# Key transposition for the attention state done on the fp16 high and low parts, with query projection and query split moved earlier in the block schedule

A Trainium2 kernel in raw Bass, reviewed for correctness before it was run.

## The reference

~~~python
import numpy as np
import jax
import jax.numpy as jnp
def _softmax(x, axis=-1):
    return jax.nn.softmax(x, axis=axis)
def _gelu(x):
    return jax.nn.gelu(x, approximate=True)
def _silu(x):
    return jax.nn.silu(x)
def _sigmoid(x):
    return jax.nn.sigmoid(x)
def _layernorm(x, axis=-1, eps=1e-05):
    m = jnp.mean(x, axis=axis, keepdims=True)
    v = jnp.var(x, axis=axis, keepdims=True)
    return (x - m) / jnp.sqrt(v + eps)
def _scatter_add(tgt, idx, src, axis=0):
    return tgt.at[idx].add(src)
def _segment_sum(src, seg, n):
    return jax.ops.segment_sum(src, seg, n)
kernel_name = 'mk_macaron_d1_jaxref_r4_5dcc6d'
def setup_inputs(seed: int=0):
    np.random.seed(seed)
    _w = jnp.asarray
    def _L0_attn_setup():
        import jax, jax.numpy as jnp
        import numpy as np
        B, T, D, H = (2, 512, 256, 16)
        HD = D // H
        key = jax.random.key(seed)
        ks = jax.random.split(key, 9)
        s = 1.0 / np.sqrt(D)
        return {'x': jax.random.normal(ks[0], (B, T, D), dtype=jnp.float32), 'Wq': jax.random.uniform(ks[1], (D, D), minval=-s, maxval=s, dtype=jnp.float32), 'bq': jax.random.uniform(ks[2], (D,), minval=-s, maxval=s, dtype=jnp.float32), 'Wk': jax.random.uniform(ks[3], (D, D), minval=-s, maxval=s, dtype=jnp.float32), 'bk': jax.random.uniform(ks[4], (D,), minval=-s, maxval=s, dtype=jnp.float32), 'Wv': jax.random.uniform(ks[5], (D, D), minval=-s, maxval=s, dtype=jnp.float32), 'bv': jax.random.uniform(ks[6], (D,), minval=-s, maxval=s, dtype=jnp.float32), 'Wo': jax.random.uniform(ks[7], (D, D), minval=-s, maxval=s, dtype=jnp.float32), 'bo': jax.random.uniform(ks[8], (D,), minval=-s, maxval=s, dtype=jnp.float32)}
    _L0_attn_in = _L0_attn_setup()
    def _L0_ffn_setup():
        import jax, jax.numpy as jnp
        import numpy as np
        EPS_LN = 1e-05
        EPS_GATE = 1e-08
        def layer_norm(x, gamma, beta):
            mu = jnp.mean(x, axis=-1, keepdims=True)
            var = jnp.mean(jnp.square(x - mu), axis=-1, keepdims=True)
            return (x - mu) * jax.lax.rsqrt(var + EPS_LN) * gamma + beta
        key = jax.random.key(seed)
        ks = jax.random.split(key, 8)
        B, S, D, E, H = (4, 1024, 256, 4, 512)
        s_in = 1.0 / np.sqrt(D)
        s_h = 1.0 / np.sqrt(H)
        return {'h': jax.random.normal(ks[0], (B, S, D), dtype=jnp.float32), 'router_w': jax.random.uniform(ks[1], (E, D), jnp.float32, -s_in, s_in), 'rn_g': jnp.ones((D,), jnp.float32), 'rn_b': jnp.zeros((D,), jnp.float32), 'w1': jax.random.uniform(ks[2], (E, D, H), jnp.float32, -s_in, s_in), 'ln_g': jnp.ones((E, H), jnp.float32), 'ln_b': jnp.zeros((E, H), jnp.float32), 'w2': jax.random.uniform(ks[3], (E, H, D), jnp.float32, -s_h, s_h), 'on_g': jnp.ones((D,), jnp.float32), 'on_b': jnp.zeros((D,), jnp.float32)}
    _L0_ffn_in = _L0_ffn_setup()
    _d = {'L0_attn_x': _L0_attn_in['x'], 'L0_attn_Wq': _L0_attn_in['Wq'], 'L0_attn_bq': _L0_attn_in['bq'], 'L0_attn_Wk': _L0_attn_in['Wk'], 'L0_attn_bk': _L0_attn_in['bk'], 'L0_attn_Wv': _L0_attn_in['Wv'], 'L0_attn_bv': _L0_attn_in['bv'], 'L0_attn_Wo': _L0_attn_in['Wo'], 'L0_attn_bo': _L0_attn_in['bo'], 'L0_ffn_router_w': _L0_ffn_in['router_w'], 'L0_ffn_rn_g': _L0_ffn_in['rn_g'], 'L0_ffn_rn_b': _L0_ffn_in['rn_b'], 'L0_ffn_w1': _L0_ffn_in['w1'], 'L0_ffn_ln_g': _L0_ffn_in['ln_g'], 'L0_ffn_ln_b': _L0_ffn_in['ln_b'], 'L0_ffn_w2': _L0_ffn_in['w2'], 'L0_ffn_on_g': _L0_ffn_in['on_g'], 'L0_ffn_on_b': _L0_ffn_in['on_b']}
    _x0 = _d['L0_attn_x']
    _d['L0_attn_x'] = jax.random.normal(jax.random.fold_in(jax.random.key(seed), 1), (2, 2048, 256), dtype=_x0.dtype)
    del _x0
    return _d
def reference(L0_attn_x, L0_attn_Wq, L0_attn_bq, L0_attn_Wk, L0_attn_bk, L0_attn_Wv, L0_attn_bv, L0_attn_Wo, L0_attn_bo, L0_ffn_router_w, L0_ffn_rn_g, L0_ffn_rn_b, L0_ffn_w1, L0_ffn_ln_g, L0_ffn_ln_b, L0_ffn_w2, L0_ffn_on_g, L0_ffn_on_b):
    def _L0_attn_ref(x, Wq, bq, Wk, bk, Wv, bv, Wo, bo):
        import jax, jax.numpy as jnp
        import numpy as np
        B, T, D, H = (2, 512, 256, 16)
        HD = D // H
        b, t, d = x.shape
        def split_heads(y):
            return y.reshape(b, t, H, HD).transpose(0, 2, 1, 3)
        Q = split_heads(x @ Wq.T + bq)
        K = split_heads(x @ Wk.T + bk)
        V = split_heads(x @ Wv.T + bv)
        Z = jnp.einsum('bhsp,bhsn->bhspn', V, K)
        Z_cum = jnp.cumsum(Z, axis=2)
        Y = jnp.einsum('bhtn,bhtpn->bhtp', Q, Z_cum)
        Y = Y.transpose(0, 2, 1, 3).reshape(b, t, d)
        return Y @ Wo.T + bo
    def _L0_ffn_ref(h, router_w, rn_g, rn_b, w1, ln_g, ln_b, w2, on_g, on_b):
        import jax, jax.numpy as jnp
        import numpy as np
        EPS_LN = 1e-05
        EPS_GATE = 1e-08
        def layer_norm(x, gamma, beta):
            mu = jnp.mean(x, axis=-1, keepdims=True)
            var = jnp.mean(jnp.square(x - mu), axis=-1, keepdims=True)
            return (x - mu) * jax.lax.rsqrt(var + EPS_LN) * gamma + beta
        D = h.shape[-1]
        h_norm = layer_norm(h, rn_g, rn_b)
        g = jax.nn.softmax(jnp.einsum('bsd,ed->bse', h_norm, router_w), axis=-1)
        top2_w, top2_idx = jax.lax.top_k(g, 2)
        top2_w = top2_w / (jnp.sum(top2_w, axis=-1, keepdims=True) + EPS_GATE)
        hid = jnp.einsum('bsd,edh->bseh', h, w1)
        hid = jax.nn.relu(layer_norm(hid, ln_g, ln_b))
        expert_out = jnp.einsum('bseh,ehd->bsed', hid, w2)
        idx = jnp.broadcast_to(top2_idx[..., None], top2_idx.shape + (D,))
        top2_out = jnp.take_along_axis(expert_out, idx, axis=-2)
        out = jnp.sum(top2_out * top2_w[..., None], axis=-2)
        return layer_norm(out, on_g, on_b)
    x = L0_attn_x
    x = x + 0.5 * _L0_ffn_ref(_layernorm(x, axis=-1), L0_ffn_router_w, L0_ffn_rn_g, L0_ffn_rn_b, L0_ffn_w1, L0_ffn_ln_g, L0_ffn_ln_b, L0_ffn_w2, L0_ffn_on_g, L0_ffn_on_b)
    x = x + _L0_attn_ref(_layernorm(x, axis=-1), L0_attn_Wq, L0_attn_bq, L0_attn_Wk, L0_attn_bk, L0_attn_Wv, L0_attn_bv, L0_attn_Wo, L0_attn_bo)
    x = x + 0.5 * _L0_ffn_ref(_layernorm(x, axis=-1), L0_ffn_router_w, L0_ffn_rn_g, L0_ffn_rn_b, L0_ffn_w1, L0_ffn_ln_g, L0_ffn_ln_b, L0_ffn_w2, L0_ffn_on_g, L0_ffn_on_b)
    return x
_drawn_inputs = setup_inputs
def setup_inputs(seed=0):
    import zlib
    import numpy as np
    out = dict(_drawn_inputs(seed))
    spreads = {'L0_ffn_rn_g': (1.0, 0.2),
     'L0_ffn_rn_b': (0.0, 0.1),
     'L0_ffn_ln_g': (1.0, 0.2),
     'L0_ffn_ln_b': (0.0, 0.1),
     'L0_ffn_on_g': (1.0, 0.2),
     'L0_ffn_on_b': (0.0, 0.1)}
    factors = {'L0_attn_bo': 64.0}
    for name, (base, spread) in spreads.items():
        noise = np.random.default_rng([zlib.crc32(name.encode()), seed]).standard_normal(out[name].shape)
        drawn = base * np.exp(spread * noise) if base else spread * noise
        out[name] = jnp.asarray(drawn.astype(out[name].dtype))
    for name, factor in factors.items():
        out[name] = (out[name] * factor).astype(out[name].dtype)
    return out
~~~

## The kernel before

This version passed the check below.

Parts that the change does not touch are left out, as marked.

~~~python
from contextlib import ExitStack
import concourse.bass as bass
from concourse import mybir
ALU = mybir.AluOpType
ACT = mybir.ActivationFunctionType
AX = mybir.AxisListType
F32 = mybir.dt.float32
F16 = mybir.dt.float16
U32 = mybir.dt.uint32
I32 = mybir.dt.int32
RMAX = bass.bass_isa.ReduceOp.max
P = 128
EPS = 1e-5
EPS_GATE = 1e-8
EXPONENT = 0x7F800000
TINY = 2.0 ** -40
TINY_ATT = 2.0 ** -16
S_SHIFT = 2.0 ** -19
STD_SHIFT = 64.0
ROUND = 2.0 ** 23
def macaron_kernel(nc, x, Wq, bq, Wk, bk, Wv, bv, Wo, bo, router_w, rn_g, rn_b, w1, ln_g, ln_b, w2, on_g, on_b, out):
    NB, T, D = x.shape
    E, _, H = w1.shape
    NT = NB * T // P
    KC = D // P
    HC = H // P
    TB = 4
    BT = TB * P
    NBLK = NT // TB
    HD = 16
    HPC = P // HD
    CH = P // 2
    NX = 16 * HPC
    GT = 16
    GQ = GT // TB
    TO = 8
    GO = GT // TO
    S2 = 2 * P
    NJ = GT + E - 1
    NP = 2 * NJ
    REG = GT * P + S2
    AHEAD = 5
    R_HS, R_HT, R_SD, R_Y, R_C = 3, 5, 5, 4, 3
    x_t = x.rearrange("b (n p) d -> p (b n) d", p=P)
    out_t = out.rearrange("b (n p) d -> p (b n) d", p=P)
    slots_in = [nc.dram_tensor(f"slots_in{b}", (E * REG, 2 * D), F16).ap() for b in range(2)]
    w2_kept = nc.dram_tensor("w2_kept", (P, 2 * HC * E * D), F16).ap()
    slots_out = [nc.dram_tensor(f"slots_out{b}", (NJ * S2, D), F32).ap() for b in range(2)]
    with ExitStack() as ctx:
        def sb(name, shape, dt=F32):
            return ctx.enter_context(nc.sbuf_tensor(name, shape, dt))
        def sem(name):
            return ctx.enter_context(nc.semaphore(name))
        banks = ctx.enter_context(nc.psum_tensor("banks", [P, 8, 512], F32))
        bank = [banks[:, i] for i in range(8)]
        X = sb("X", [P, NT, D])
# ... lines 57 to 188 left out
        choice = sb("choice", [P, 1024])
        def part(k, shape):
            names = "abcd"[:len(shape)]
            n = 1
# ... lines 193 to 280 left out
        ROUTED = (0, 2, 3, 5, 6, 8, 10, 11, 13, 14, 16)
        OCTET_AT = (5, 10)
        C_AT = 1
        OFFSET_AT = 14
# ... lines 285 to 314 left out
        ROW_AT = 8
        LOGITS_IN = [ROW_AT + 3 + TO * (o + 1) - 1 for o in range(GO)]
        MOVES = (2, 3)
# ... lines 318 to 333 left out
        def _(sp):
# ... lines 335 to 364 left out
            def load_slots(p):
                G, J = group(p)
# ... lines 367 to 381 left out
            def store_slots(p, k):
                G, J = group(p)
                S = 2 * p + k
# ... lines 385 to 416 left out
            def expand(c):
# ... lines 418 to 420 left out
                for j in range(HPC):
                    rows = slice(j * HD, (j + 1) * HD)
                    sp.dma_start(qx[rows, c % 2, j], qp[rows, :, :, cols]).then_inc(a_qx[c % 2], 16)
            def turn_row(i):
                sp.wait_ge(r_hl, i + 1)
# ... lines 426 to 445 left out
        def _(pool):
# ... lines 447 to 612 left out
            def key_low(n):
                wait(pool, a_kh, n + 1)
                pool.tensor_tensor(kp[:, n % 2, :, 1], kf, kp[:, n % 2, :, 0], ALU.subtract).then_inc(a_kl, 1)
            def score_low(c, m):
                wait(pool, a_sh, KC * c + (m + 1))
                wait(pool, a_y, c - 1)
                pool.tensor_tensor(shl[:, c % 2, 1, m], sm[:, m], shl[:, c % 2, 0, m], ALU.subtract).then_inc(a_sl, 1)
            def attention():
                add_bias(0)
# ... lines 622 to 649 left out
        def _(dve):
# ... lines 651 to 674 left out
            def row_low(i):
                dve.wait_ge(r_hh, i + 1)
                dve.tensor_tensor(rows_of(i)[:, 1], h_of(i), rows_of(i)[:, 0], ALU.subtract).then_inc(r_hl, 1)
            def logits(O):
                ts = slice(O % GO * TO, (O % GO + 1) * TO)
# ... lines 680 to 688 left out
                dve.tensor_tensor(lgd[:, :, :], lgc[:, :, :], lmax[:, :].unsqueeze(2).to_broadcast([P, TO, E]),
                                  ALU.subtract).then_inc(r_lgd, 1)
            def choose(O):
                ts = slice(O % GO * TO, (O % GO + 1) * TO)
# ... lines 693 to 785 left out
            def std_parts(p):
# ... lines 787 to 790 left out
                dve.scalar_tensor_tensor(out=s12[:, p % 2, 1], in0=sd, scalar=1.0 / STD_SHIFT,
                                         in1=s12[:, p % 2, 0], op0=ALU.mult, op1=ALU.subtract).then_inc(b_s12, 1)
            def relu_low(p, k):
                dve.wait_ge(b_Rh, 2 * p + k + 1)
                ms = slice(2 * k, 2 * k + 2)
                dve.scalar_tensor_tensor(out=Rl[:, p % 2, ms].rearrange("p m t -> p (m t)"), in0=bank[k][:, :],
                                         scalar=0.0, in1=Rh[:, p % 2, ms].rearrange("p m t -> p (m t)"),
                                         op0=ALU.max, op1=ALU.subtract).then_inc(b_Rl, 1)
            def add_offset(Q):
                dve.wait_ge(r_hh, TB * (Q + 1))
# ... lines 801 to 803 left out
            def token_sum(i):
                r, b = i % R_C, i % 2
                G = i // GT
# ... lines 807 to 824 left out
            def max_row(k):
                dve.wait_ge(p_mt, k + 1)
                step(dve.tensor_reduce(mxr[:, k:k + 1], max_bank(k)[0:4, 0:P], AX.X, ALU.max))
                dve.tensor_scalar(mxd[:, k, :], identf[0:4, 0:4], mxr[:, k:k + 1], None, ALU.mult).then_inc(p_md, 1)
            def max_everywhere(k):
                dve.wait_ge(p_mb, k + 1)
# ... lines 831 to 838 left out
            def weights():
# ... lines 840 to 846 left out
                def router_weights():
# ... lines 848 to 863 left out
                    dve.scalar_tensor_tensor(out=routw[:, :, E:2 * E], in0=rwg[:, :, :], scalar=qr,
                                             in1=routw[:, :, 0:E], op0=ALU.mult, op1=ALU.subtract).then_inc(p_rw, 1)
                    dve.wait_ge(p_rt, 2)
                    dve.tensor_copy(routc[:, :], bank[7][:, 2 * P:2 * P + E]).then_inc(p_rc, 1)
                def centre(e):
# ... lines 869 to 872 left out
                    dve.tensor_tensor(w1r[:, e], w1r[:, e], w128[:, e].unsqueeze(1).to_broadcast([P, KC, H]),
                                      ALU.subtract).then_inc(p_ws, 1)
                    dve.wait_ge(p_ws, e + 1)
                    step(dve.tensor_reduce(rsum[:, ks], w1r[:, e], AX.X, ALU.add))
# ... lines 877 to 913 left out
                def w1_low(c, m):
                    dve.wait_ge(p_w1h, HC * c + m + 1)
                    dve.tensor_tensor(w1l[c][m][:, :, :], w1r[:, :, c, m * P:(m + 1) * P], w1h[c][m][:, :, :],
                                      ALU.subtract).then_inc(p_w1l, 1)
                def w2_low(k):
                    dve.wait_ge(p_w2h, k + 1)
                    dve.scalar_tensor_tensor(out=w2l[k][:, :, :], in0=w2r[:, :, k, :], scalar=q2, in1=w2h[k][:, :, :],
                                             op0=ALU.mult, op1=ALU.subtract).then_inc(p_w2l, 1)
                def output_scale():
                    dve.wait_ge(l_w2, 16 * 2)
# ... lines 924 to 1055 left out
            def last_outs(k):
                ts = range(TB * k, TB * (k + 1))
                for t in ts:
                    last = dve.scalar_tensor_tensor(out=yA3[:, t], in0=yA3[:, t], scalar=amv3[:, t, 0:1], in1=ong[:, :],
                                                    op0=ALU.subtract, op1=ALU.mult)
                step(last)
                dve.wait_ge(c_rs, 3 * GT + k + 1)
# ... lines 1063 to 1087 left out
            def hT_low(n):
                for c in range(KC):
                    wait(dve, s_hTh, KC * n + (c + 1))
                    dve.tensor_tensor(hTl[:, c, :], bank[6 + c][:, :], hTh[:, c, :],
                                      ALU.subtract).then_inc(s_hTl, 1)
            def attention_maxima():
                dve.wait_ge(l_att, 16 * 11)
# ... lines 1095 to 1110 left out
                step(dve.tensor_scalar(sc[:, 6:7], qi[:, 5:6], qi[:, 5:6], None, ALU.mult))
                dve.tensor_scalar(iys, sc[:, 6:7], qi[:, 5:6], 1.0 / S_SHIFT, ALU.mult, ALU.mult)
                dve.tensor_scalar(bqk[:, :, :], bqk[:, :, :], sa, None, ALU.mult)
                dve.tensor_scalar(bvB[:, :], bvB[:, :], sa, None, ALU.mult).then_inc(p_q, 1)
            def weight_low(k):
                dve.wait_ge(a_wh, k + 1)
                dve.scalar_tensor_tensor(out=wTl[:, k].rearrange("p c n -> p (c n)"), in0=bank[6 + k % 2][:, :],
                                         scalar=qa, in1=wTh[:, k].rearrange("p c n -> p (c n)"),
                                         op0=ALU.mult, op1=ALU.subtract).then_inc(a_wl, 1)
            def query_low(n):
                wait(dve, a_qh, n + 1)
                for b in range(2):
                    wait(dve, a_qx[b], NX * 2 * n)
                for c in range(KC):
                    high, low = (qp[:, c, b].rearrange("p (a t) -> p a t", t=CH) for b in range(2))
                    last = dve.tensor_tensor(low, qf[n % 2][c][:, :, 0], high, ALU.subtract)
                last.then_inc(a_qp, 1)
            def ktok_low(n):
                for j in range(2):
                    wait(dve, a_kth, 2 * n + (j + 1))
                    rows = slice(2 * j, 2 * j + 2)
                    dve.tensor_tensor(ktok[:, n % 2, 1, rows].rearrange("p t d -> p (t d)"), bank[6 + j][:, :],
                                      ktok[:, n % 2, 0, rows].rearrange("p t d -> p (t d)"),
                                      ALU.subtract).then_inc(a_ktl, 1)
            def values(n):
                wait(dve, a_kt, 2 * n + 2)
                wait(dve, a_kl, n + 1)
                for j in range(2):
                    wait(dve, a_v, 2 * n + (j + 1))
                    dve.scalar_tensor_tensor(out=vf[:, 2 * j:2 * j + 2],
                                             in0=bank[6 + j][:, :].rearrange("p (t d) -> p t d", t=2), scalar=aev,
                                             in1=bvB[:, :].unsqueeze(1).to_broadcast([P, 2, D]),
                                             op0=ALU.mult, op1=ALU.add).then_inc(a_vf, 1)
            def value_low(n):
                wait(dve, a_vh, n + 1)
                dve.tensor_tensor(vtok[:, n % 2, 1], vf, vtok[:, n % 2, 0], ALU.subtract).then_inc(a_vl, 1)
            def mask_scores(c, m):
                wait(dve, a_s, KC * c + (m + 1))
                wait(dve, a_sl, KC * (c - 1) + (m + 1))
                dve.scalar_tensor_tensor(out=sm[:, m], in0=bank[m][:, :].rearrange("p (j t) -> p j t", t=CH),
                                         scalar=S_SHIFT, in1=causal[:, :].unsqueeze(1).to_broadcast([P, HPC, CH]),
                                         op0=ALU.mult, op1=ALU.mult).then_inc(a_sm, 1)
# ... lines 1153 to 1165 left out
            def attention():
                query_low(0)
                ktok_low(0)
                values(0)
# ... lines 1170 to 1174 left out
                for c in range(NT):
                    n, t = c // TB, c % TB
                    more, next_block = c + 1 < NT, n + 1 < NBLK
                    if more:
                        mask_scores(c + 1, 0)
                    if t == 0 and next_block:
                        hT_low(n + 1)
                    if c > 0:
                        wait(dve, a_wo, c)
                        if octet_in(c, 0) is not None:
                            logits(octet_in(c, 0))
                        if octet_in(c, 2) is not None:
                            place(octet_in(c, 2))
                        update_x(c - 1)
                    if more:
                        mask_scores(c + 1, 1)
                        state(c + 1, 0)
                    if t == 2 and next_block:
                        query_low(n + 1)
                        ktok_low(n + 1)
                    if t == 3 and next_block:
                        value_low(n + 1)
                    if t == 0 and n + 2 < NBLK:
                        x_stats(n + 2)
                    if leaving(c - 3) is not None:
                        token_out(leaving(c - 3))
                    if leaving(c - 1) is not None:
                        token_sum(leaving(c - 1))
                    if quad_in(c - 2) is not None:
                        quad_factors(quad_in(c - 2))
                    if row_in(c - 1) is not None:
                        row_low(row_in(c - 1))
                    if quad_in(c) is not None:
                        quad_norm(quad_in(c))
                    if octet_in(c, 1) is not None:
                        choose(octet_in(c, 1))
                    if c == LOGITS_IN[-1] + 2:
                        tables(2)
                    if c == LOGITS_IN[-1] + 4:
                        positions(2)
                        gates(2)
                    if more:
                        state(c + 1, 1)
                    if t == 2 and next_block:
                        values(n + 1)
                update_x(NT - 1)
            mixture(0)
            attention()
            mixture(1)
        @block.scalar
        def _(act):
            act.dma_start(rw[:, :], router_w).then_inc(l_rw, 16)
            for d, v in ((rngc, rn_g), (rnbc, rn_b)):
                act.dma_start(d[:, :], v.rearrange("(c p) -> p c", p=P), allow_slow_non_contiguous=True).then_inc(l_rw, 16)
            for d, v in ((gamx, ln_g), (betx, ln_b)):
                act.dma_start(d[:, :], v.rearrange("e n -> (e n)").rearrange("(p k) -> p k", p=P)).then_inc(l_bet, 16)
            act.dma_start(gamB[:, :, :].rearrange("p e n -> p (e n)"),
                          ln_g.rearrange("(a e) n -> a (e n)", a=1).to_broadcast([P, E * H])).then_inc(l_gam, 16)
            def row(i):
                Q, t, G = i // TB, i % GT, i // GT
                b, k = Q % GQ, i % TB
                act.wait_ge(r_nr, Q + 1)
# ... lines 1237 to 1246 left out
            def row_T(i):
                act.wait_ge(r_T, turned(i) + 1)
                wait(act, r_L, i - 3)
                act.activation(hTa[:, i % 4].rearrange("p c t -> p (c t)"), token_bank(i)[:, 0:D].bitcast(F16),
                               ACT.Copy).then_inc(r_hT, 1)
            def exps(O):
                ts = slice(O % GO * TO, (O % GO + 1) * TO)
                act.wait_ge(r_lgd, O + 1)
                act.activation(ex[:, ts], lgd[:, :, :], ACT.Exp).then_inc(r_ex, 1)
            def std_row(p):
                act.wait_ge(b_sdT, p + 1)
                act.activation(hT[0:1, p % R_HT, 1::2, :],
                               bank[4][0:1, D:2 * D].bitcast(F16).rearrange("p (k t) -> p k t", k=2),
                               ACT.Copy).then_inc(b_sdr, 1)
            def relu_high(p, k):
                act.wait_ge(b_A, 2 * p + k + 1)
# ... lines 1263 to 1265 left out
            def scale_out(p, k):
                S = 2 * p + k
                act.wait_ge(b_O, S + 1)
                act.wait_ge(b_sd, p + 1)
                wait(act, st_y[S % R_Y], 16 * (S // R_Y))
                act.activation(ysb[:, S % R_Y], bank[2 + k][:, 0:D], ACT.Copy,
                               scale=stds[:, p % R_SD, k, 1:2]).then_inc(b_Y, 1)
            def first_weighted(i):
# ... lines 1274 to 1277 left out
                yA, yB, acc = out_of(i)
                act.activation(acc[:, r], yA[:, r], ACT.Copy,
                               scale=gate[:, G % 2, 0, i % GT:i % GT + 1]).then_inc(c_ya, 1)
            def last_weighted(t):
                act.wait_ge(g_y3[t // TB], 32 * TB)
                act.wait_ge(r_gate, 4)
                act.activation(yA3[:, t], yA3[:, t], ACT.Copy, scale=gate[:, 1, 0, t:t + 1]).then_inc(c_ya, 1)
            def tokens(lo, hi):
                for i in range(lo, hi):
# ... lines 1287 to 1290 left out
            def weights():
# ... lines 1292 to 1296 left out
                def w1T_copy(e):
                    for b in range(2):
# ... lines 1299 to 1301 left out
                        act.activation(w1T[:, e % 2, 2 * b:2 * b + 2, :].rearrange("p c n -> p (c n)"),
                                       bank[(2 * e + b) % 3][:, :], ACT.Copy).then_inc(p_wtc, 1)
                def gram_high(e):
                    act.wait_ge(p_g, e + 1)
                    for c in range(KC):
                        last = act.activation(gramh[c][:, e, :], bank[4 + e % 2][:, c * D:(c + 1) * D], ACT.Copy,
                                              scale=gscale)
                    last.then_inc(p_gh, 1)
                def w1_high(c, m):
                    act.wait_ge(p_w1g, E)
                    act.activation(w1h[c][m][:, :, :], w1r[:, :, c, m * P:(m + 1) * P], ACT.Copy).then_inc(p_w1h, 1)
                def w2_high(k):
                    act.wait_ge(p_q, 2)
                    act.activation(w2h[k][:, :, :], w2r[:, :, k, :], ACT.Copy, scale=q2).then_inc(p_w2h, 1)
                tokens(0, 4)
                centre(0)
# ... lines 1318 to 1328 left out
                act.wait_ge(p_q, 1)
                act.activation(gamB[:, :, :], gamB[:, :, :], ACT.Copy, scale=q1).then_inc(p_gam, 1)
                gram_high(0)
                exps(1)
# ... lines 1333 to 1392 left out
            def keys_ahead():
                for o in range(GO):
                    act.wait_ge(sc_h[o], 32 * TO * 2)
                qk_copy(0, 1, [kf[:, c] for c in range(KC)])
                key_high(0)
            def h_rows(n, tiles):
# ... lines 1399 to 1406 left out
            def hT_high(n):
                for c in range(KC):
                    wait(act, s_T, KC * n + (c + 1))
                    if c == 0:
                        wait(act, a_v, 2 * n)
                    act.activation(hTh[:, c, :], bank[6 + c][:, :], ACT.Copy).then_inc(s_hTh, 1)
            def weight_high(k):
                act.wait_ge(a_w, k + 1)
                act.wait_ge(p_q, 3)
                src = bank[6 + k % 2][:, :]
                if k < 3:
                    act.activation(wTh[:, k].rearrange("p c n -> p (c n)"), src, ACT.Copy, scale=qa).then_inc(a_wh, 1)
                else:
                    act.activation(woT[:, :, :].rearrange("p c n -> p (c n)"), src, ACT.Copy).then_inc(a_wh, 1)
            def qk_copy(n, k, dst):
                if k == 1:
                    wait(act, a_vl, n)
                for c in range(KC):
                    wait(act, a_qk, 4 * n + (2 * (1 - k) + c + 1))
                    src = bank[6 + c][:, :]
                    if k == 0:
                        src = src.rearrange("p (a t) -> p a t", t=CH).unsqueeze(2).to_broadcast([P, 2 * TB, 2, CH])
                    act.activation(dst[c], src, ACT.Identity, bias=bqk[:, k, c:c + 1], scale=aev).then_inc(a_qf, 1)
            def query_high(n):
                for b in range(2):
                    wait(act, a_qx[b], NX * 2 * n)
                wait(act, a_qf, 4 * n + 4)
                for c in range(KC):
                    last = act.activation(qp[:, c, 0].rearrange("p (a t) -> p a t", t=CH), qf[n % 2][c][:, :, 0],
                                          ACT.Copy)
                last.then_inc(a_qh, 1)
            def key_high(n):
                wait(act, a_qf, 4 * n + 2)
                act.activation(kp[:, n % 2, :, 0], kf, ACT.Copy).then_inc(a_kh, 1)
            def ktok_high(n):
                for j in range(2):
                    wait(act, a_kt, 2 * n + (j + 1))
                    act.activation(ktok[:, n % 2, 0, 2 * j:2 * j + 2].rearrange("p t d -> p (t d)"),
                                   bank[6 + j][:, :], ACT.Copy).then_inc(a_kth, 1)
            def value_high(n):
                wait(act, a_vf, 2 * n + 2)
                act.activation(vtok[:, n % 2, 0], vf, ACT.Copy).then_inc(a_vh, 1)
            def score_high(c, m):
                wait(act, a_sm, KC * c + (m + 1))
                wait(act, a_y, c - 1)
                act.activation(shl[:, c % 2, 0, m], sm[:, m], ACT.Copy).then_inc(a_sh, 1)
            def y_copy(c):
                wait(act, a_y, c + 1)
                wait(act, a_yt, c)
                y = banks[:, 3:5, 0:D].rearrange("p a (x r d) -> p a x r d", r=2, d=HD)
                ys = ysb_a.rearrange("p a (x d) -> p a x d", d=HD)
                for r in range(2):
                    rows = slice(r * CH, (r + 1) * CH)
                    last = act.activation(ys[rows], y[rows, :, :, r], ACT.Copy, scale=iys[rows])
                last.then_inc(a_ysb, 1)
            def yT_copy(c):
                wait(act, a_yt, c + 1)
                wait(act, a_wo, c)
                act.activation(yT.rearrange("p r (a t) -> p r a t", a=2),
                               bank[4][:, 0:D].rearrange("p (a r t) -> p r a t", a=2, r=2), ACT.Copy).then_inc(a_ytc, 1)
            def attention():
                qk_copy(0, 0, qf[0])
                query_high(0)
                ktok_high(0)
# ... lines 1471 to 1473 left out
                for r in range(R_Y):
                    act.wait_ge(st_y[r], 16 * uses(2 * NP, r, R_Y))
                for m in range(KC):
                    score_high(0, m)
                for c in range(NT):
                    n, t = c // TB, c % TB
                    next_block = n + 1 < NBLK
                    if c > 0:
                        yT_copy(c - 1)
                    if t == 0 and next_block:
                        hT_high(n + 1)
                    if t == 3 and n + 2 < NBLK:
                        h_rows(n + 2, range(2, TB))
                    if t == 3 and next_block:
                        value_high(n + 1)
                    if c + 1 < NT:
                        for m in range(KC):
                            score_high(c + 1, m)
                    if t == 2 and next_block:
                        ktok_high(n + 1)
                    y_copy(c)
                    if leaving(c - 1) is not None:
                        first_weighted(leaving(c - 1))
                    if row_in(c) is not None:
                        row(row_in(c))
                    if octet_in(c, 0) is not None:
                        exps(octet_in(c, 0))
                    if t == 0 and next_block:
                        qk_copy(n + 1, 1, [kf[:, c] for c in range(KC)])
                        key_high(n + 1)
                    if t == 1 and next_block:
                        qk_copy(n + 1, 0, qf[(n + 1) % 2])
                        query_high(n + 1)
                    if t == 2 and n + 2 < NBLK:
                        h_rows(n + 2, range(0, 2))
                yT_copy(NT - 1)
            mixture(0)
            attention()
            mixture(1)
        @block.tensor
        def _(pe):
            def w1_T(e):
                pe.wait_ge(p_c, KC * e + KC)
                for b in range(2):
                    wait(pe, p_wtc, 2 * e + b - 2)
                    for j in range(2):
                        for c in range(KC):
                            last = pe.transpose(bank[(2 * e + b) % 3][:, j * D + c * P:j * D + (c + 1) * P],
                                                w1r[:, e, c, (2 * b + j) * P:(2 * b + j + 1) * P], identf[:, :])
                    last.then_inc(p_wt, 1)
            def w1_gram(e):
# ... lines 1525 to 1534 left out
            def maxima_T(k):
# ... lines 1536 to 1540 left out
                if k == 3:
                    pe.wait_ge(r_cnt, 2 * GO)
                pe.transpose(max_bank(k)[0:4, 0:P], mx[:, k, :], identf[:, :]).then_inc(p_mt, 1)
            def maxima_all(k):
                pe.wait_ge(p_md, k + 1)
                pe.matmul(max_bank(k)[:, P:P + 4], ones4[:, :], mxd[:, k, :], start=True, stop=True).then_inc(p_mb, 1)
            def row_T(i):
# ... lines 1548 to 1552 left out
                for k in range(2):
                    for c in range(KC):
                        j = 2 * k + c
                        last = pe.transpose(o[:, j * P:(j + 1) * P], rows_of(i)[:, k, c * P:(c + 1) * P], ident16[:, :])
                last.then_inc(r_T, 1)
            def router(i):
# ... lines 1559 to 1625 left out
            def expert(p):
                G, J = group(p)
# ... lines 1628 to 1680 left out
            def mixture(f):
# ... lines 1682 to 1718 left out
                if f == 0:
                    projected(0, 1)
                for k in range(2):
                    layer2(p0 + NP - 1, k, e[p0 + NP - 1])
# ... lines 1723 to 1735 left out
            def rows_out_T(n):
                wait(pe, s_h, n + 1)
                wait(pe, a_vf, 2 * n)
                for c in range(KC):
                    for t in range(TB):
                        last = pe.transpose(bank[6 + c][:, t * P:(t + 1) * P], h[:, t, c * P:(c + 1) * P], identf[:, :])
                    last.then_inc(s_T, 1)
            def weight_T(k):
# ... lines 1744 to 1747 left out
                for c in range(KC):
                    for o in range(KC):
                        last = pe.transpose(bank[6 + k % 2][:, c * D + o * P:c * D + (o + 1) * P],
                                            wqkv[:, k, o, c * P:(c + 1) * P], identf[:, :])
                last.then_inc(a_w, 1)
            def split_product(o, lhs, rhs, start, stop, **kw):
                (lh, ll), (rh, rl) = lhs, rhs
                pe.matmul(o, lh, rh, start=start, stop=False, **kw)
                pe.matmul(o, lh, rl, start=False, stop=False, **kw)
                return pe.matmul(o, ll, rh, start=False, stop=stop, **kw)
            def projected(n, k):
                for m in range(KC):
                    if k == 1:
                        wait(pe, s_hTl, KC * n + KC)
                    else:
                        wait(pe, a_qf, 4 * n + (m + 1))
                    cols = slice(m * P, (m + 1) * P)
                    for c in range(KC):
                        last = split_product(bank[6 + m][:, :],
                                             (wTh[:, k, c, cols], wTl[:, k, c, cols]),
                                             (hTh[:, c, :], hTl[:, c, :]),
                                             c == 0, c == KC - 1)
                    last.then_inc(a_qk, 1)
            def keys_T(n):
                wait(pe, a_qf, 4 * n + 4)
                for j in range(2):
                    for t in range(2 * j, 2 * j + 2):
                        for m in range(KC):
                            last = pe.transpose(bank[6 + j][:, (t % 2) * D + m * P:(t % 2) * D + (m + 1) * P],
                                                kf[:, m, t * P:(t + 1) * P], identf[:, :])
                    last.then_inc(a_kt, 1)
            def values(n):
                for j in range(2):
                    wait(pe, a_ktl, 2 * n + (j + 1))
                    for t in range(2 * j, 2 * j + 2):
                        rows = slice(t * P, (t + 1) * P)
                        for c in range(KC):
                            last = split_product(bank[6 + j][:, (t % 2) * D:(t % 2 + 1) * D],
                                                 (hTh[:, c, rows], hTl[:, c, rows]),
                                                 (wTh[:, 2, c, :], wTl[:, 2, c, :]),
                                                 c == 0, c == KC - 1)
                    last.then_inc(a_v, 1)
            def scores(c, m):
                n, t = c // TB, c % TB
                if m == 0:
                    if t == 0:
                        wait(pe, a_kl, n + 1)
                    wait(pe, a_qx[c % 2], NX * (c // 2 + 1))
                wait(pe, a_sm, KC * (c - 1) + (m + 1))
                for half in range(2):
                    rows = slice(half * CH, (half + 1) * CH)
                    cols = slice(t * P + half * CH, t * P + (half + 1) * CH)
                    last = split_product(bank[m][rows, :].rearrange("p (j t) -> p j t", t=CH),
                                         (kp[:, n % 2, m, 0, cols], kp[:, n % 2, m, 1, cols]),
                                         (qx[:, c % 2, :, m, 0, rows], qx[:, c % 2, :, m, 1, rows]),
                                         True, True)
                last.then_inc(a_s, 1)
            def outputs(c):
# ... lines 1806 to 1809 left out
                for half in range(2):
                    for m in range(KC):
                        pe.matmul(bank[3 + half][:, m * P:(m + 1) * P],
                                  qf[par][m][:, 2 * t + half].rearrange("p a t -> p (a t)"), zst[:, c % 2, half, m, :],
                                  start=(m == 0), stop=False, skip_group_check=True)
                wait(pe, a_sl, KC * (c + 1))
                if t == 0:
                    wait(pe, a_vl, n + 1)
                for hd in range(0, KC * HPC, 2):
                    m, j = hd // HPC, hd % HPC
                    vs = slice(hd * HD, (hd + 2) * HD)
                    for half in range(2):
                        rows = slice(half * CH, (half + 1) * CH)
                        last = split_product(bank[3 + half][:, vs],
                                             (shl[rows, c % 2, 0, m, j:j + 2], shl[rows, c % 2, 1, m, j:j + 2]),
                                             (vtok[rows, par, 0, t, vs], vtok[rows, par, 1, t, vs]),
                                             False, hd == KC * HPC - 2, skip_group_check=True)
                last.then_inc(a_y, 1)
            def keys_values(c, half):
# ... lines 1829 to 1833 left out
                wait(pe, a_z, 2 * c + half + 1)
                rows = slice(half * CH, (half + 1) * CH)
                for m in range(KC):
                    cols = slice(m * P, (m + 1) * P)
                    last = split_product(bank[2][:, cols], (ktok[rows, par, 0, t, cols], ktok[rows, par, 1, t, cols]),
                                         (vtok[rows, par, 0, t, cols], vtok[rows, par, 1, t, cols]),
                                         c % GT == 0 and half == 0 and m == 0, True, skip_group_check=True)
                last.then_inc(a_dz, 1)
            def y_T(c):
                wait(pe, a_ysb, c + 1)
                for m in range(KC):
                    last = pe.transpose(bank[4][:, m * P:(m + 1) * P], ysb_a[:, m, :], identf[:, :])
                last.then_inc(a_yt, 1)
            def project(c):
# ... lines 1848 to 1856 left out
            def attention():
                projected(0, 0)
                keys_T(0)
                values(0)
                for m in range(KC):
                    scores(0, m)
                keys_values(0, 0)
                rows_out_T(1)
                for c in range(NT):
                    n, t = c // TB, c % TB
                    if c + 1 < NT:
                        scores(c + 1, 0)
                    if c > 0:
                        y_T(c - 1)
                    if c + 1 < NT:
                        scores(c + 1, 1)
                    if c > 0:
                        project(c - 1)
                    if c + 1 < NT:
                        keys_values(c, 1)
                    if t == 2 and n + 1 < NBLK:
                        keys_T(n + 1)
                    outputs(c)
                    if c + 1 < NT:
                        keys_values(c + 1, 0)
                    if t == 0 and n + 1 < NBLK:
                        projected(n + 1, 1)
                    if t == 1 and n + 1 < NBLK:
                        projected(n + 1, 0)
                    if t == 2 and n + 1 < NBLK:
                        values(n + 1)
                    if t == 3 and n + 2 < NBLK:
                        rows_out_T(n + 2)
                y_T(NT - 1)
                project(NT - 1)
            mixture(0)
            attention()
            mixture(1)
_INS = ['L0_attn_x', 'L0_attn_Wq', 'L0_attn_bq', 'L0_attn_Wk', 'L0_attn_bk', 'L0_attn_Wv', 'L0_attn_bv', 'L0_attn_Wo',
        'L0_attn_bo', 'L0_ffn_router_w', 'L0_ffn_rn_g', 'L0_ffn_rn_b', 'L0_ffn_w1', 'L0_ffn_ln_g', 'L0_ffn_ln_b',
        'L0_ffn_w2', 'L0_ffn_on_g', 'L0_ffn_on_b']
_OUTS = [((2, 2048, 256), 'float32')]
def kernel(**inputs):
    import numpy as _np
    import concourse.bacc as _bacc
    from concourse import mybir as _mybir
    from concourse.bass_utils import run_bass_kernel_spmd as _run
    nc = _bacc.Bacc("TRN2", target_bir_lowering=False, num_devices=1)
    arrays, args = {}, []
    for name in _INS:
        a = _np.ascontiguousarray(inputs[name])
        arrays[f"in_{name}_dram"] = a
        args.append(nc.dram_tensor(f"in_{name}_dram", a.shape, _mybir.dt.from_np(a.dtype), kind="ExternalInput").ap())
    for i, (shape, dtype) in enumerate(_OUTS):
        dt = _mybir.dt.from_np(_np.dtype(dtype))
        args.append(nc.dram_tensor(f"out_{i}_dram", shape, dt, kind="ExternalOutput").ap())
# ... lines 1913 to 1916 left out
~~~

## The change

The token-major keys used to come from fp32 transposes of `kf`, which were then split into fp16 high and low parts. The split already exists in `kp`, so `keys_T` now transposes those fp16 parts, the high part into bank 6 and the low part into bank 7. ScalarE and VectorE then each make one plain copy into `ktok`. The query projection, its PSUM copy and `query_low` also move to earlier points of the block's second tile, so that the next block's expanded queries are ready sooner.

~~~diff
--- before.py
+++ after.py
@@ -1125,14 +1125,11 @@
                     high, low = (qp[:, c, b].rearrange("p (a t) -> p a t", t=CH) for b in range(2))
                     last = dve.tensor_tensor(low, qf[n % 2][c][:, :, 0], high, ALU.subtract)
                 last.then_inc(a_qp, 1)
             def ktok_low(n):
-                for j in range(2):
-                    wait(dve, a_kth, 2 * n + (j + 1))
-                    rows = slice(2 * j, 2 * j + 2)
-                    dve.tensor_tensor(ktok[:, n % 2, 1, rows].rearrange("p t d -> p (t d)"), bank[6 + j][:, :],
-                                      ktok[:, n % 2, 0, rows].rearrange("p t d -> p (t d)"),
-                                      ALU.subtract).then_inc(a_ktl, 1)
+                wait(dve, a_kt, 2 * n + 2)
+                dve.tensor_copy(ktok[:, n % 2, 1].rearrange("p t d -> p (t d)"),
+                                bank[7][:, :].bitcast(F16)).then_inc(a_ktl, 1)
             def values(n):
                 wait(dve, a_kt, 2 * n + 2)
                 wait(dve, a_kl, n + 1)
                 for j in range(2):
@@ -1189,9 +1186,8 @@
                     if more:
                         mask_scores(c + 1, 1)
                         state(c + 1, 0)
                     if t == 2 and next_block:
-                        query_low(n + 1)
                         ktok_low(n + 1)
                     if t == 3 and next_block:
                         value_low(n + 1)
                     if t == 0 and n + 2 < NBLK:
@@ -1214,8 +1210,10 @@
                         positions(2)
                         gates(2)
                     if more:
                         state(c + 1, 1)
+                    if t == 1 and next_block:
+                        query_low(n + 1)
                     if t == 2 and next_block:
                         values(n + 1)
                 update_x(NT - 1)
             mixture(0)
@@ -1438,12 +1436,11 @@
             def key_high(n):
                 wait(act, a_qf, 4 * n + 2)
                 act.activation(kp[:, n % 2, :, 0], kf, ACT.Copy).then_inc(a_kh, 1)
             def ktok_high(n):
-                for j in range(2):
-                    wait(act, a_kt, 2 * n + (j + 1))
-                    act.activation(ktok[:, n % 2, 0, 2 * j:2 * j + 2].rearrange("p t d -> p (t d)"),
-                                   bank[6 + j][:, :], ACT.Copy).then_inc(a_kth, 1)
+                wait(act, a_kt, 2 * n + 1)
+                act.activation(ktok[:, n % 2, 0].rearrange("p t d -> p (t d)"), bank[6][:, :].bitcast(F16),
+                               ACT.Copy).then_inc(a_kth, 1)
             def value_high(n):
                 wait(act, a_vf, 2 * n + 2)
                 act.activation(vtok[:, n % 2, 0], vf, ACT.Copy).then_inc(a_vh, 1)
             def score_high(c, m):
@@ -1488,8 +1485,10 @@
                         value_high(n + 1)
                     if c + 1 < NT:
                         for m in range(KC):
                             score_high(c + 1, m)
+                    if t == 1 and next_block:
+                        qk_copy(n + 1, 0, qf[(n + 1) % 2])
                     if t == 2 and next_block:
                         ktok_high(n + 1)
                     y_copy(c)
                     if leaving(c - 1) is not None:
@@ -1501,9 +1500,8 @@
                     if t == 0 and next_block:
                         qk_copy(n + 1, 1, [kf[:, c] for c in range(KC)])
                         key_high(n + 1)
                     if t == 1 and next_block:
-                        qk_copy(n + 1, 0, qf[(n + 1) % 2])
                         query_high(n + 1)
                     if t == 2 and n + 2 < NBLK:
                         h_rows(n + 2, range(0, 2))
                 yT_copy(NT - 1)
@@ -1769,17 +1767,18 @@
                                              c == 0, c == KC - 1)
                     last.then_inc(a_qk, 1)
             def keys_T(n):
                 wait(pe, a_qf, 4 * n + 4)
-                for j in range(2):
-                    for t in range(2 * j, 2 * j + 2):
+                wait(pe, a_kl, n + 1)
+                for part in range(2):
+                    for t in range(TB):
                         for m in range(KC):
-                            last = pe.transpose(bank[6 + j][:, (t % 2) * D + m * P:(t % 2) * D + (m + 1) * P],
-                                                kf[:, m, t * P:(t + 1) * P], identf[:, :])
+                            last = pe.transpose(bank[6 + part][:, :].bitcast(F16)[:, t * D + m * P:t * D + (m + 1) * P],
+                                                kp[:, n % 2, m, part, t * P:(t + 1) * P], ident16[:, :])
                     last.then_inc(a_kt, 1)
             def values(n):
                 for j in range(2):
-                    wait(pe, a_ktl, 2 * n + (j + 1))
+                    wait(pe, (a_kth, a_ktl)[j], n + 1)
                     for t in range(2 * j, 2 * j + 2):
                         rows = slice(t * P, (t + 1) * P)
                         for c in range(KC):
                             last = split_product(bank[6 + j][:, (t % 2) * D:(t % 2 + 1) * D],
@@ -1873,17 +1872,17 @@
                     if c > 0:
                         project(c - 1)
                     if c + 1 < NT:
                         keys_values(c, 1)
+                    if t == 1 and n + 1 < NBLK:
+                        projected(n + 1, 0)
                     if t == 2 and n + 1 < NBLK:
                         keys_T(n + 1)
                     outputs(c)
                     if c + 1 < NT:
                         keys_values(c + 1, 0)
                     if t == 0 and n + 1 < NBLK:
                         projected(n + 1, 1)
-                    if t == 1 and n + 1 < NBLK:
-                        projected(n + 1, 0)
                     if t == 2 and n + 1 < NBLK:
                         values(n + 1)
                     if t == 3 and n + 2 < NBLK:
                         rows_out_T(n + 2)
~~~

## The check

The check is the build for the chip, then a run in the instruction-level simulator with its race detector on. The run must end, and the outputs must be finite and agree with the reference within bounds. The ways it can end:

A. it passes
B. a data race: two accesses to the same memory (SBUF, PSUM or DRAM) that nothing orders, a PSUM bank conflict among them
C. a semaphore race: a wait that different increments can meet, or an increment or clear that is not ordered with a wait and can change what the wait sees
D. deadlock or hang: instructions wait on each other for ever, whether the build finds the cycle, the simulator stops, or the run times out
E. NaN or inf turns up in an output or on the way
F. wrong values: finite, but they differ from the reference by more than the check allows
G. a read of memory that was never written or still holds another tile's data, or an access out of bounds
H. the build refuses the kernel: no space, an operand or instruction that the hardware rules do not allow, or a check of the builder such as low-precision accumulation
I. the chip stops the program with an error

## The review, before the run

**Semaphore counts.**
- `keys_T(n)` still raises `a_kt` twice, but 2n+1 now means "high parts in bank 6" and 2n+2 means "low parts in bank 7". `ktok_high` waits for 2n+1 and reads bank 6. `ktok_low` waits for 2n+2 and reads bank 7.
- `a_kth` and `a_ktl` now rise once per block, 8 in all. Their visible waiter, `wait(pe, (a_kth, a_ktl)[j], n + 1)`, matches.
- A leftover `2 * n + 2` wait on either in an omitted line would hang. PE waits for both in `values`, before any `keys_values` of that block, so no such wait is needed.

**Banks 6 and 7.**
- `keys_T` keeps `wait(pe, a_qf, 4 * n + 4)`, so both query copies have left the banks.
- ScalarE reads bank 6 while PE fills bank 7, which is a different bank.
- `values` overwrites bank 6 after `a_kth` and bank 7 after `a_ktl`. `rows_out_T` still waits for `a_vf`.

**`kp`.**
- The new reader waits for `a_kl` n+1. Pool raises it after waiting for `a_kh`, so both parts are covered; `scores` relies on the same chain.
- The next writer of that half is `key_high(n+2)`. It follows `projected(n+2, 1)`, which comes after `keys_T(n)` in PE order.

**`ktok`.**
- Block n+1 overwrites block n-1's half. `a_kt` is raised after block n-1's last `keys_values` in PE order.
- VectorE no longer waits for `a_kth`, but it no longer reads the high part. The two engines write disjoint parts.

**`kf`, `vf`, `qf`, `qp`.**
- DVE `values` keeps its `a_kt` and `a_kl` waits before writing `vf`.
- The earlier `qk_copy(n+1, 0)` writes `qf[(n+1) % 2]`, last read by PE in `outputs(4n-1)`. `projected(n+1, 0)` at c = 4n+1 is still after that.
- DVE's old read of that buffer is closed through `a_qp`, the expansions and the `a_qx` wait in `query_high(n)`.
- `query_low` keeps its own `a_qx` and `a_qh` waits.

**Deadlock, c = 4n+1.**
- PE's `projected(n+1, 0)` needs `qk_copy(n+1, 1)` from ScalarE's trip 4n. `project(4n)` just before it already needs `yT_copy(4n)` from ScalarE's trip 4n+1, so nothing new is required.
- ScalarE's `qk_copy(n+1, 0)` comes before `y_copy`, and PE's projection comes before `outputs`. The orders agree.
- Of PE's `outputs`, `score_high(4n+2)` needs only `outputs(4n)`.
- DVE now stops at the end of this trip for `query_high(n+1)`, which needs `expand(4n+3)`. That reuses the slot of `scores(4n+1)`, issued in PE trip 4n.
- Row work of DVE trip 4n+1 precedes the stop. The row work of trip 4n+2 already followed `query_low` in the old order, so SP could not have relied on it.

**Deadlock, c = 4n+2.**
- DVE's `state(4n+3, 0)` precedes `ktok_low`, and PE's `keys_T` precedes `outputs`. What PE needs first, `state(4n+2, 1)`, is from DVE trip 4n+1, before the new stop.
- The new `a_kl` wait needs `key_low(n+1)`, whose input `key_high(n+1)` ends ScalarE's trip 4n. Even a Pool placement after `score_low(4n+3)` closes, since that needs only `scores(4n+3)` and `outputs(4n+1)`.
- In the prologue, `keys_T(0)` needs `key_low(0)`, fed by `keys_ahead`. `scores(0, 0)` already waited for it shortly afterwards.

**Shapes and dtypes.**
- A 512-word fp32 bank viewed as F16 has 1024 columns. `t * D + m * P` runs to 896 + 128 = 1024, so the bank is filled and every column read was written.
- Input, identity and output are all fp16, as in `row_T`. The Trainium skill's PSUM page says transposes write the input dtype uncast. Unit-step runs of 128 satisfy its pairing rule.
- `part` is local to `keys_T`, so it does not disturb the outer helper of that name.

**Numerics.** Transposing the high and low parts gives the same numbers as splitting after transposition. The following `values` matmuls open with start set.

**Least trust.** The Pool order around `key_low`, which is not shown, now gates `keys_T` before `outputs`.

Chances: A 87, B 3, C 1, D 5, E 0.5, F 1.5, G 0.5, H 1, I 0.5.
Forecast: A.

## The result

The version passed the check. It also gave the right result on a Trainium2 chip.

## Which parts matter

Each of these was run through the same check:

- the change without its part at lines 1129 to 1134 (from `for j in range(2):`) of the kernel before: failed with a data race ("PsumBankConflict: PSUM bank conflict (core 0): PE WRITE(banks) and the earlier DVE READ(banks) both use PSUM bank 6, partitions 0-31, and nothing orders them: the earlier instruction is DVE instruction #895 and engine PE is only synchronized with DVE instructions through #892. Two engines may not access one 2048-byte PSUM bank within the same 32-partition quadrant at the same time, reads included and whether or not their bytes overlap (here partitions 0-127 on DVE and 0-127 on PE): the bank is one single-ported RAM per partition and the hardware does not")
- the change without its part at lines 1442 to 1492 (from `for j in range(2):`) of the kernel before: failed with a data race ("PsumBankConflict: PSUM bank conflict (core 0): DVE READ(banks) and the earlier Activation READ(banks) both use PSUM bank 7, partitions 0-31, and nothing orders them: the earlier instruction is Activation instruction #372 and engine DVE is only synchronized with Activation instructions through #370. Two engines may not access one 2048-byte PSUM bank within the same 32-partition quadrant at the same time, reads included and whether or not their bytes overlap (here partitions 0-127 on Activation and 0-127 on DVE): the bank is one single-ported RAM per parti")
- the change without its part at lines 1773 to 1781 (from `for j in range(2):`) of the kernel before: produced NaN or inf ("NonfiniteError: banks has 2027 nan elements, 1.546478271484375%")

## Why

The change moves both the data and the hand-over of banks 6 and 7. It holds because the producer, both readers and the next writer were changed together. The three runs with a part left out show this.

**One reader per bank.** `keys_T(n)` raises `a_kt` to 2n+1 after filling bank 6 with the high parts, and to 2n+2 after filling bank 7 with the low parts. `ktok_high` waits for `2 * n + 1` and reads only bank 6. `ktok_low` waits for `2 * n + 2` and reads only bank 7. No wait between these two copies is needed.

With the part at lines 1442 to 1492 left out, the old `ktok_high` reads bank 7 after 2n+2, the same value on which the new `ktok_low` starts. The tool reported exactly those two engines on bank 7, both as reads.

**One release per bank.** PE `values` overwrites bank 6 after `a_kth` and bank 7 after `a_ktl`: `wait(pe, (a_kth, a_ktl)[j], n + 1)`. Each counter rises once per block, so it ends at 8 for NBLK = 8, and the largest wait there is 8.

With the part at lines 1129 to 1134 left out, VectorE still reads bank 6, but PE's release of bank 6 comes from ScalarE alone. The tool reported PE's write against VectorE's read of bank 6. That hybrid also waits for `a_kth` 2 in block 0, a count that one rise per block gives only in block 1; the race was reported first.

**The bit layout.** The copies view a bank as fp16, so PE has to put fp16 there, and `pe.transpose(..., kp[...], ident16[:, :])` does. With PE's part left out, fp32 words were read as fp16 pairs and NaN appeared.

The count fits. 2027 is 1.546 % of 131072, which is 128 partitions times 1024 fp16 columns, or one bank. Low halves of fp32 words carry nearly arbitrary mantissa bits, so about 1 in 32 of the 65536 low halves, or 2048, should have an all-ones fp16 exponent. Which of the two banks was reported is not settled.

**The new input of `keys_T`.** It now reads `kp` instead of `kf`, and Pool writes the low part. `wait(pe, a_kl, n + 1)` orders that write. Without it, the `a_qf` wait says nothing about Pool's subtraction, and a data race would be expected (not run).

**Accumulation.** Each column group of `values` opens with start at `c == 0`, so nothing from the transposes is added in.

**The earlier query work.** In the tile with `t == 1`, PE runs `projected(n + 1, 0)` before `outputs(c)`, and ScalarE runs `qk_copy(n + 1, 0, ...)` before `y_copy(c)`, so the orders agree.

VectorE's `query_low(n + 1)` waits for `query_high(n + 1)`, which ends the same ScalarE trip. What the ScalarE code in view needs from VectorE in that trip (`mask_scores`) stands before `query_low` in VectorE's order.

**Not settled.** No run isolates the earlier query work. The second run's range also covers the place where the earlier `qk_copy` call is added, but its reported race is explained by `ktok_high` alone. The positions of `key_low` on Pool and of `expand` on SP lie in omitted lines; the passing run shows only that they fit.

## On a chip

This version also gave the right result on a Trainium2 chip. One thing a simulator pass alone leaves open is whether silicon treats the written-bits and the half-word layout after a 2-byte transpose as modelled: the Trainium skill's PSUM page measures that such a transpose writes in 4-byte pairs and never accumulates. The unit-step runs of 128 and the start flag on the following matmuls keep the code inside those rules.

## The review in hindsight

The forecast was right. The deciding step was the bank accounting: "`ktok_high` waits for 2n+1 and reads bank 6. `ktok_low` waits for 2n+2 and reads bank 7", followed by "`values` overwrites bank 6 after `a_kth` and bank 7 after `a_ktl`". Each of the two bank-conflict runs breaks one half of the first statement; in the VectorE run the second then no longer covers every reader of bank 6.

The dtype step, "Input, identity and output are all fp16", is the one the NaN run breaks.

The step on VectorE's earlier stop also used a sound argument: the row work of the following trip already stood behind `query_low` in the old order, so SP could not have relied on it. No run tests that step by itself.

The least-trusted place, Pool's order around `key_low`, was a fair choice, because it gates PE through a new wait and its position lies in omitted lines. The pass shows that it fits. No real flaw stands out, though the argument on VectorE's stop leaves out `logits` and `update_x` of the following trip, which stood before `query_low` in the old order and now stand after it.

## What to carry to other kernels

When a change redistributes PSUM banks among engines, list for each bank the one writer, every reader and the counter that releases it to the next writer. Two readers of the same bank and 32-partition quadrant, on different engines, that start on the same semaphore value with nothing else ordering them can conflict even though both only read. Where each reader copies a whole bank, the next writer has to be ordered after that bank's own reader. When readers view a bank in another dtype, check that the producer writes that dtype, since fp32 words read as fp16 pairs gave NaN here.
